# A change to a kernel

A Trainium2 kernel in raw Bass for eight cores. Each change is traced through the code before it is run; then its result is given, and at the end why.

## The inputs

From the reference program:

~~~python
kernel_name = 'mk_seq_preln_d1_jaxref_1024_51de8e'
def setup_inputs(seed: int = 0):
    np.random.seed(seed)
    _w = jnp.asarray
    def _L0_attn_setup():
        import jax, jax.numpy as jnp
        import numpy as np
        B, T, D = (1, 2048, 1024)
        H = 16
        HD = D // H
        WINDOW = 128
        NEG = -10000000000.0
        def _mask(t):
            i = jnp.arange(t)[:, None]
            j = jnp.arange(t)[None, :]
            return ((j <= i) & (j >= i - WINDOW)).astype(jnp.float32)
        def _genetic_fitness(g):
            t = g.shape[2]
            dot = jnp.einsum('bhid,bhjd->bhij', g, g)
            nrm = jnp.linalg.norm(g, axis=-1)
            corr = dot / (nrm[..., :, None] * nrm[..., None, :] + 1e-08)
            corr = jnp.nan_to_num(corr, nan=0.0, posinf=1.0, neginf=-1.0)
            m = _mask(t)[None, None]
            corr = corr * m
            corr = (corr + 1.0) / 2.0
            gene_means = jnp.mean(corr, axis=3)
            denom = gene_means + 0.5
            sum_inv = jnp.sum(1.0 / denom, axis=2, keepdims=True)
            gene_fitness = 1.0 / (denom * sum_inv)
            weighted = corr * gene_fitness[..., None]
            masked = weighted * m + (1.0 - m) * NEG
            return jax.nn.softmax(masked, axis=-1)
        key = jax.random.key(seed)
        ks = jax.random.split(key, 7)
        s = 1.0 / np.sqrt(D)
        return {'x': jax.random.normal(ks[0], (B, T, D), jnp.float32), 'Wg': jax.random.normal(ks[1], (D, D), jnp.float32) * s, 'bg': jax.random.normal(ks[2], (D,), jnp.float32) * 0.01, 'Wv': jax.random.normal(ks[3], (D, D), jnp.float32) * s, 'bv': jax.random.normal(ks[4], (D,), jnp.float32) * 0.01, 'Wo': jax.random.normal(ks[5], (D, D), jnp.float32) * s, 'bo': jax.random.normal(ks[6], (D,), jnp.float32) * 0.01}
    _L0_attn_in = _L0_attn_setup()
    def _L0_ffn_setup():
        import jax, jax.numpy as jnp
        import numpy as np
        import math
        BETA = 0.9
        THRESHOLD = 1.0
        NUM_STEPS = 5
        ALPHA = 2.0
        @jax.custom_vjp
        def spike_fn(u):
            return (u > 0).astype(u.dtype)
        def _spike_fwd(u):
            return (spike_fn(u), u)
        def _spike_bwd(u, g):
            s = jnp.pi / 2.0 * ALPHA * u
            return (g * (ALPHA / 2.0) / (1.0 + s * s),)
        spike_fn.defvjp(_spike_fwd, _spike_bwd)
        key = jax.random.key(seed)
        k1, k2, k3 = jax.random.split(key, 3)
        n_embd = 1024
        x = jax.random.normal(k1, (4, 2048, n_embd), dtype=jnp.float32)
        W_fc = jax.random.normal(k2, (4 * n_embd, n_embd), dtype=jnp.float32) / math.sqrt(n_embd)
        W_proj = jax.random.normal(k3, (n_embd, 4 * n_embd), dtype=jnp.float32) / math.sqrt(4 * n_embd)
        return {'x': x, 'W_fc': W_fc, 'W_proj': W_proj}
    _L0_ffn_in = _L0_ffn_setup()
    _d = {
        "L0_attn_x": _L0_attn_in["x"],
        "L0_attn_Wg": _L0_attn_in["Wg"],
        "L0_attn_bg": _L0_attn_in["bg"],
        "L0_attn_Wv": _L0_attn_in["Wv"],
        "L0_attn_bv": _L0_attn_in["bv"],
        "L0_attn_Wo": _L0_attn_in["Wo"],
        "L0_attn_bo": _L0_attn_in["bo"],
        "L0_ffn_W_fc": _L0_ffn_in["W_fc"],
        "L0_ffn_W_proj": _L0_ffn_in["W_proj"],
    }
    _x0 = _d["L0_attn_x"]
    _d["L0_attn_x"] = jax.random.normal(jax.random.fold_in(jax.random.key(seed), 1), (8, 2048, 1024), dtype=_x0.dtype)
    del _x0
    return _d
~~~

## The kernel

This version passes the check below. Parts that the changes do not touch are left out, as marked.

~~~python
import contextlib
import numpy as np
import ml_dtypes
import concourse.bass as bass
import concourse.mybir as mybir
F32 = mybir.dt.float32
BF16 = mybir.dt.bfloat16
AF = mybir.ActivationFunctionType
ALU = mybir.AluOpType
AX = mybir.AxisListType.X
T, D, H, HD, FF = 2048, 1024, 16, 64, 4096
NT = T // 128
NC = D // 128
NF = FF // 128
BLK = 12288
NX = 7
ND = 32
BETA, THRESHOLD, NUM_STEPS = 0.9, 1.0, 5
CONST_VALS = [0.0, 1.0, 1e-8, 1e-5]
def spike_count(y):
    one, beta = np.float32(THRESHOLD), np.float32(BETA)
    mem, n = np.float32(0.0), 0
    for _ in range(NUM_STEPS):
        reset = np.float32(1.0) if mem - one > 0 else np.float32(0.0)
        mem = np.float32(np.float32(np.float32(beta * mem) + y) - reset * one)
        n += 1 if mem - one > 0 else 0
    return n
def spike_thresholds():
    found = []
    for k in range(1, NUM_STEPS + 1):
        lo, hi = 0, int(np.float32(4.0).view(np.int32))
        while hi - lo > 1:
            mid = (lo + hi) // 2
            if spike_count(np.int32(mid).view(np.float32)) >= k:
                hi = mid
            else:
                lo = mid
        found.append(float(np.int32(lo).view(np.float32)))
    return found
def build_core():
    nc = bass.Bass("TRN2", target_bir_lowering=False)
    xin = nc.dram_tensor("xin", [T, D], F32, kind="ExternalInput")
    wgT = nc.dram_tensor("wgT", [D, D], F32, kind="ExternalInput")
    wvT = nc.dram_tensor("wvT", [D, D], F32, kind="ExternalInput")
    woT = nc.dram_tensor("woT", [D, D], F32, kind="ExternalInput")
    wfcT = nc.dram_tensor("wfcT", [D, FF], F32, kind="ExternalInput")
    wprojT = nc.dram_tensor("wprojT", [FF, D], F32, kind="ExternalInput")
    bgo = nc.dram_tensor("bgo", [2, D], F32, kind="ExternalInput")
    bvp = nc.dram_tensor("bvp", [128, NC], F32, kind="ExternalInput")
    identb = nc.dram_tensor("identb", [128, 128], BF16, kind="ExternalInput")
    onesf = nc.dram_tensor("onesf", [128, 128], F32, kind="ExternalInput")
    onesb = nc.dram_tensor("onesb", [128, 64], BF16, kind="ExternalInput")
    w64 = nc.dram_tensor("w64", [128, 128], BF16, kind="ExternalInput")
    band = nc.dram_tensor("band", [128, 1024], BF16, kind="ExternalInput")
    constsI = nc.dram_tensor("constsI", [128, 4], F32, kind="ExternalInput")
    out = nc.dram_tensor("out", [T, D], F32, kind="ExternalOutput")
    x2d = nc.dram_tensor("x2d", [T, D], F32)
    xtd = nc.dram_tensor("xtd", [NT, 128, D], BF16)
    es = contextlib.ExitStack()
    def sem(name):
        return es.enter_context(nc.semaphore("sem_" + name))
    KB = 1024
    base = (nc.sbuf_base + 63) // 64 * 64
    def at(name, off, n, dt):
        return nc.alloc_sbuf_tensor_at(name, [128, n], dt, offset=base + off)
    o = 0
    con_sb = at("con_sb", o, 4, F32)
    mv = at("mv", o + 32, 8, F32)
    st6 = [at(f"st6{i}", o + 64 + 64 * i, 12, F32) for i in range(2)]
    rstd = at("rstd", o + 192, 4, F32)
    lnv = at("lnv", o + 224, 4, F32)
# ... lines 72 to 79 left out
    onesb_sb = at("onesb_sb", o + 1088, 64, BF16)
    onesf_sb = at("onesf_sb", o + 1216, 128, F32)
    inv_sb = at("inv_sb", o + 1728, 256, F32)
    bvp_sb = at("bvp_sb", o + 2752, NC, F32)
    band_sb = at("band_sb", o + 2784, 1024, BF16)
    w64_sb = at("w64_sb", 4864, 128, BF16)
    bandm = at("bandm", 5120, 256, BF16)
    lni = at("lni", 5632, 32, F32)
    o = 5760
    bvrep = at("bvrep", o, 1024, BF16)
    bgB = at("bgB", o + 2 * KB, 1024, F32)
    cvec = at("cvec", o + 6 * KB, 1024, F32)
    xnTc = [at(f"xnT{i}", o + 6 * KB + 2 * KB * (i - 2), 1024, BF16) for i in range(2, 4)]
    cvh = at("cvh", o, 1024, BF16)
    frb = [at(f"frb{i}", o + 2 * KB * (i + 1), 512, F32) for i in range(3)]
    o += 10 * KB
    wo_sb = at("wo_sb", o, 8192, BF16)
    wpC = at("wpC", o, 8192, BF16)
    o += 16 * KB
    wg_sb = at("wg_sb", o, 8192, BF16)
    wv_sb = at("wv_sb", o + 16 * KB, 8192, BF16)
    wfcA = at("wfcA", o, 4 * 4096, BF16)
    o += 32 * KB
    R1 = at("R1", o, 4 * BLK, BF16)
    wfcB = at("wfcB", o, 4 * 4096, BF16)
    bo_sb = at("bo_sb", o + 2 * (3 * BLK + 8192 + 2048), 1024, F32)
    xe = [at(f"xe{i}", o + 2 * 3 * BLK + 4 * KB * i, 1024, F32) for i in range(4)]
    g_2 = at("g_2", o + 2 * 2 * BLK, 1024, F32)
    wpA = at("wpA", o + 32 * KB, 8 * 1024, BF16)
# ... lines 109 to 125 left out
    prod = at("prod", w, 1024, F32)
    w += 4 * KB
    gh2 = [at(f"gh2{i}", w + 2 * KB * i, 1024, BF16) for i in range(2)]
    w = o
    e_sb = [at(f"e{i}", w + 2 * KB * i, 1024, BF16) for i in range(4)]
    hB = at("hB", w, 8 * 512, BF16)
    w += 8 * KB
    pvT = [at(f"pvT{i}", w + 4 * KB * i, 2048, BF16) for i in range(2)]
    wpD = at("wpD", w, 4 * 1024, BF16)
    w += 8 * KB
    xr = [at(f"xr{i}", w + 4 * KB * i, 1024, F32) for i in range(2)]
    xT2b = at("xT2b", w, 4096, BF16)
    w += 8 * KB
    x2 = [at(f"x2{i}", w + 4 * KB * i, 1024, F32) for i in range(2)]
    x2r = [at(f"x2r{i}", w + 4 * KB * i, 1024, F32) for i in range(2)]
    w += 8 * KB
    rec = at("rec", w + 2 * KB, 512, F32)
    x2n = at("x2n", w + 4 * KB, 1024, BF16)
    xt2 = [at(f"xt2{i}", w + 6 * KB * i, 1024, BF16) for i in range(2)]
    ob = [at(f"ob{i}", w + 2 * KB * i, 512, F32) for i in range(3)]
    cnt = [at(f"cnt{i}", w + 6 * KB + KB * i, 512, BF16) for i in range(2)]
    w += 8 * KB
    xT2a = at("xT2a", w, 4096, BF16)
    xT2 = [xT2a, xT2b]
    esb = contextlib.ExitStack()
    psT = [esb.enter_context(nc.psum_tensor(f"psT{i}", [128, 1024], BF16)) for i in range(2)]
    esb.close()
    ps = es.enter_context(nc.psum_tensor("ps", [128, 4096], F32))
    def bank(k, n=1):
        return ps[:, 512 * k:512 * (k + n)]
    SB = [6, 2]
    FB = [6, 7, 2, 3]
    YB = [4, 0]
# ... lines 159 to 166 left out
    s_xe = [sem(f"xe{i}") for i in range(4)]
    s_bn, s_mv, s_lv, s_rs, s_xn = sem("bn"), sem("mv"), sem("lv"), sem("rs"), sem("xn")
    s_trx, s_xT = sem("trx"), sem("xT")
    s_G, s_g, s_sq, s_ssq = sem("G"), sem("g"), sem("sq"), sem("ssq")
    s_nm, s_id, s_bs, s_li = sem("nm"), sem("id"), sem("bs"), sem("li")
    s_lq, s_rq, s_gh = sem("lq"), sem("rq"), sem("gh")
    s_W, s_pw, s_ge, s_inv = sem("W"), sem("pw"), sem("ge"), sem("inv")
    s_g2 = sem("g2")
    s_tg = [sem(f"tg{i}") for i in range(3)]
    s_tg2 = [sem(f"tg2{i}") for i in range(2)]
    s_V, s_vev, s_bvr = sem("V"), sem("vev"), sem("bvr")
    s_Vh, s_vh = sem("Vh"), sem("vh")
    s_is, s_sm, s_scl, s_cm, s_cv = sem("is"), sem("sm"), sem("scl"), sem("cm"), sem("cv")
    s_S, s_e, s_m = sem("S"), sem("e"), sem("m")
    s_den, s_PV, s_ln, s_rec, s_pv = sem("den"), sem("PV"), sem("ln"), sem("rec"), sem("pv")
    s_xr = [sem("xr0"), sem("xr1")]
    s_O, s_x2, s_ch = sem("O"), sem("x2"), sem("ch")
    s_x2st = [sem("x2st0"), sem("x2st1")]
    s_mv2, s_bn2, s_lv2, s_rs2, s_x2n = (sem("mv2"), sem("bn2"), sem("lv2"), sem("rs2"),
                                         sem("x2n"))
    s_t2, s_xt2 = sem("t2"), sem("xt2")
    s_xst = [sem("xst0"), sem("xst1")]
    s_xT2 = {b: sem(f"xT2{b}") for b in range(1, 4)}
    s_F, s_r, s_h = sem("F"), sem("r"), sem("h")
    s_pj, s_y, s_c, s_o = sem("pj"), sem("y"), sem("c"), sem("o")
    s_x2r = [sem("x2r0"), sem("x2r1")]
    s_out = [sem(f"out{i}") for i in range(3)]
    for i, v in enumerate(CONST_VALS):
        nc.const_aps.register(F32, v, con_sb[:, i:i + 1])
    CST = [(onesb_sb, onesb), (bvp_sb, bvp), (w64_sb, w64)]
    N_CST = 16 * (1 + len(CST))
    TH = spike_thresholds()
    def gT(t, c, r0, n=1):
        a = BLK * (t // 4) + 512 * c + 128 * (t % 4)
        return R1[r0:r0 + 64, a:a + 128 * n]
    def g2T(t, c, r0, n=1):
        a = BLK * (t // 4) + 4096 + 512 * c + 128 * (t % 4)
        return R1[r0:r0 + 64, a:a + 128 * n]
    def turned(t, second):
        a = BLK * (t // 4) + (4096 if second else 0)
        return R1[:, a:a + 4096].rearrange("p (c q) -> p c q", c=NC)[
            :, :, 128 * (t % 4):128 * (t % 4) + 128]
    def vtile(t):
        a = BLK * (t // 4) + 8192 + 1024 * (t % 4)
        return R1[:, a:a + 1024]
    def by_head(tensor, off, row):
        return bass.AP(tensor, off, [[row, 128], [1, H], [0, HD]])
    def heads(ap):
        return ap.rearrange("p (h d) -> p h d", h=H)
    def wfc(k, f):
        src, kk = (wfcA, k) if k < 4 else (wfcB, k - 4)
        return src[:, 4096 * kk + 128 * f:4096 * kk + 128 * f + 128]
    def wproj(f, nh):
        for src, f0, f1 in ((wpA, 0, 8), (wpB, 8, 20), (wpC, 20, 28), (wpD, 28, 32)):
            if f0 <= f < f1:
                return src[:, 1024 * (f - f0) + 512 * nh:1024 * (f - f0) + 512 * nh + 512]
    def hid(f):
        return hA[:, 512 * f:512 * f + 512] if f < 24 else hB[:, 512 * (f - 24):512 * (f - 23)]
    def scores(u):
        ap = bank(SB[u % 2], 2).rearrange("p (a k) -> p a k", a=2)
        return ap[:, :, 128:512] if u < 8 else ap
    def shares(tensor, u):
        ap = tensor[:].rearrange("p (a k) -> p a k", a=2)
        return ap[:, :, 128:512] if u < 8 else ap
    def x_tile(t):
        return xe[t - 2] if 2 <= t < 6 else xa[t % 2]
    def wait_x(engine, t):
        if 2 <= t < 6:
            engine.wait_ge(s_xe[t - 2], 16)
        else:
            engine.wait_ge(s_x[t % 2], 16 * (t // 2 + 1 if t < 2 else t // 2 - 1))
    def gene_bank(t, nh):
        return {(1, 0): 1, (1, 1): 4, (2, 1): 5}.get((t, nh), 2 + nh)
    def gene_count(t, nh):
        return t + 1 + 3 * nh if t < 3 else 2 * t + nh + 1
    def gene_tile(t):
        return g_2 if t == 2 else g_sb[t % 2]
    V_ORDER = [(v, 0) for v in range(4)] + [(v, 1) for v in range(4)] + \
        [(v, nh) for v in range(4, NT - 3) for nh in range(2)]
    V_BEHIND = [0, 0, 0, 2, 3, 2, 2, 2, 2, 2, 2, 2, 2, 1, 1, 1]
    V_UNTIL = [sum(V_BEHIND[:t + 1]) for t in range(NT)]
    def values_at(t):
        return range(V_UNTIL[t] - V_BEHIND[t], V_UNTIL[t])
    def v_done(v):
        return V_ORDER.index((v, 1)) + 1
    def value_bank(i):
        return 4 + i % 2
    def wait_turned(engine, t, second):
        if second:
            engine.wait_ge(s_tg2[t % 2], 16 * (t // 2 + 1))
        else:
            engine.wait_ge(s_tg[t % 3], 16 * (t // 3 + 1))
    NB = 2 * (NT - 1) + 9 + 1
    def o_chunk(d):
        return d - 5 if 0 <= d - 5 < 2 * NT else None
    def x2_chunk(d):
        return d - 6 if 0 <= d - 6 < 2 * NT else None
    def at_step(d, first):
        return (d - first) // 2 if d >= first and (d - first) % 2 == 0 and \
            (d - first) // 2 < NT else None
    def early_f(d):
        return [2 * (d - ND), 2 * (d - ND) + 1] if d >= ND else []
    N_EARLY = 2 * (NB - ND)
    def unit_genes(engine, t):
        engine.wait_ge(s_rq, t + 1)
        if t >= 2:
            engine.wait_ge(s_gh, t)
        if t >= 3:
            engine.wait_ge(s_W, 2 * (t - 1))
            engine.wait_ge(s_g2, t - 2)
            wait_turned(engine, t - 3, False)
        engine.tensor_tensor(heads(ghat[t % 3][:]), heads(gene_tile(t)[:]),
                             by_head(rq, 16 * (t % 2), 32), ALU.mult).then_inc(s_gh, 1)
    def sync_program(sp):
        sp.dma_start(out=xa[0][:], in_=xin[0:128, :]).then_inc(s_x[0], 16)
        sp.dma_start(out=con_sb[:], in_=constsI[:]).then_inc(s_con, 16)
        sp.dma_start(out=ident_sb[:], in_=identb[:]).then_inc(s_id, 16)
        sp.dma_start(out=bgB[0:1, :], in_=bgo[0:1, :]).then_inc(s_bg, 16)
        sp.dma_start(out=onesf_sb[:], in_=onesf[:]).then_inc(s_bg, 16)
        sp.dma_start(out=xa[1][:], in_=xin[128:256, :]).then_inc(s_x[1], 16)
        sp.dma_start(out=xe[0][:], in_=xin[256:384, :]).then_inc(s_xe[0], 16)
        sp.dma_start(out=band_sb[:, 0:256], in_=band[:, 0:256]).then_inc(s_bd, 16)
        def load_x(t):
            sp.wait_ge(s_xn, t - 1)
            sp.dma_start(out=x_tile(t)[:], in_=xin[128 * t:128 * (t + 1), :]
                         ).then_inc(s_xe[t - 2] if t < 6 else s_x[t % 2], 16)
# ... lines 293 to 296 left out
        for t in range(2, NT + 2):
# ... lines 298 to 308 left out
            if 2 <= t <= NT + 1:
                q = t - 2
                sp.wait_ge(s_gh, q + 1)
                sp.dma_start_transpose(out=turned(q, False), in_=ghat[q % 3][:]
                                       ).then_inc(s_tg[q % 3], 16)
# ... lines 314 to 319 left out
        sp.dma_start_transpose(out=turned(NT - 1, True), in_=gh2[(NT - 1) % 2][:]
                               ).then_inc(s_tg2[(NT - 1) % 2], 16)
        def load_xr(tt):
            if tt >= 2:
                sp.wait_ge(s_x2, 2 * tt - 2)
            sp.dma_start(out=xr[tt % 2][:], in_=xin[128 * tt:128 * (tt + 1), :]
                         ).then_inc(s_xr[tt % 2], 16)
        def load_xT2(b):
            for i in range(2):
                sp.wait_ge(s_xst[i], 16 * 2 * b)
            if b >= 2:
                sp.wait_ge(s_F, NF * (b - 1))
            sp.dma_start(out=xT2[b % 2][:].rearrange("p (t k) -> p t k", t=4),
                         in_=xtd[4 * b:4 * b + 4, :, :].rearrange("t p k -> p t k")
                         ).then_inc(s_xT2[b], 16)
        def load_x2r(tt):
            if tt >= 2:
                sp.wait_ge(s_o, 2 * tt - 2)
            sp.wait_ge(s_x2st[tt % 2], 16 * (tt // 2 + 1))
            sp.dma_start(out=x2r[tt % 2][:], in_=x2d[128 * tt:128 * (tt + 1), :]
                         ).then_inc(s_x2r[tt % 2], 16)
        def store_xt(tt):
            sp.wait_ge(s_xt2, tt + 1)
            sp.dma_start(out=xtd[tt, :, :], in_=xt2[tt % 2][:]).then_inc(s_xst[tt % 2], 16)
        sp.wait_ge(s_V, 2 * NT - 4)
        sp.wait_ge(s_inv, NT)
        for t in range(NT - 3, NT):
            wait_turned(sp, t, False)
        for t in range(NT - 2, NT):
            wait_turned(sp, t, True)
        load_xr(0)
        load_xr(1)
        for tt in range(NT):
            sp.wait_ge(s_x2, 2 * tt + 2)
            if tt + 2 < NT:
                load_xr(tt + 2)
            sp.dma_start(out=x2d[128 * tt:128 * (tt + 1), :], in_=x2[tt % 2][:]
                         ).then_inc(s_x2st[tt % 2], 16)
            if tt - 1 >= 4:
                store_xt(tt - 1)
        store_xt(NT - 1)
        load_xT2(1)
        sp.wait_ge(s_x2n, NT)
        for i in range(2):
            sp.wait_ge(s_x2st[i], 16 * NT // 2)
        load_x2r(0)
        load_x2r(1)
        for tt in range(NT):
            if tt % 4 == 0 and tt // 4 + 2 < 4:
                load_xT2(tt // 4 + 2)
            for nh in range(2):
                n = 2 * tt + nh
                sp.wait_ge(s_o, n + 1)
                sp.dma_start(out=out[128 * tt:128 * (tt + 1), 512 * nh:512 * nh + 512],
                             in_=ob[n % 3][:]).then_inc(s_out[n % 3], 16)
            if tt + 2 < NT:
                load_x2r(tt + 2)
        for i in range(3):
            sp.wait_ge(s_out[i], 16 * len(range(i, 2 * NT, 3)))
    def gpsimd_program(gp):
        def load_cols(dst, src, nh, s):
            gp.dma_start(out=dst[:].rearrange("p (c d) -> p c d", c=NC)[:, :, 512 * nh:512 * nh + 512],
                         in_=src[:].rearrange("(c p) d -> p c d", p=128)[:, :, 512 * nh:512 * nh + 512]
                         ).then_inc(s, 16)
        for nh in range(2):
            load_cols(wg_sb, wgT, nh, s_wg[nh])
        gp.wait_ge(s_wg[1], 16)
        load_cols(wv_sb, wvT, 0, s_wv[0])
        gp.wait_ge(s_bd, 16)
        wait_x(gp, 3)
        wait_x(gp, 4)
        load_cols(wv_sb, wvT, 1, s_wv[1])
        def load_wfc(k):
            dst = wfcA[:, 4096 * k:4096 * (k + 1)] if k < 4 else wfcB[:, 4096 * (k - 4):4096 * (k - 3)]
            gp.dma_start(out=dst, in_=wfcT[128 * k:128 * (k + 1), :]).then_inc(s_wfc, 16)
        for t in range(NT):
            if t == NT - 1:
                gp.wait_ge(s_G, 2 * NT)
                load_wfc(0)
                load_wfc(1)
            if 5 <= t < 13:
                c = t - 5
                gp.dma_start(out=wo_sb[:, 1024 * c:1024 * c + 1024],
                             in_=woT[128 * c:128 * c + 128, :]).then_inc(s_wo, 16)
            if t == 0:
                unit_genes(gp, 2)
            elif 2 <= t < NT - 2:
                unit_genes(gp, t + 1)
            gp.wait_ge(s_inv, t + 1)
            gp.wait_ge(s_gh, t + 1)
            if t >= 2:
                wait_turned(gp, t - 2, True)
            gp.tensor_tensor(heads(gh2[t % 2][:]), heads(ghat[t % 3][:]),
                             by_head(inv_sb, H * t, 256), ALU.mult).then_inc(s_g2, 1)
        gp.wait_ge(s_PV, 4)
        gp.wait_ge(s_Vh, 4)
        load_wfc(2)
        gp.wait_ge(s_PV, 8)
        load_wfc(3)
        gp.wait_ge(s_PV, 12)
        load_wfc(4)
        gp.wait_ge(s_PV, 15)
        load_wfc(5)
        gp.wait_ge(s_PV, 18)
        load_wfc(6)
        gp.wait_ge(s_PV, 21)
        load_wfc(7)
        def load_wproj(dst, f0, f1, s):
            gp.dma_start(out=dst[:].rearrange("p (j d) -> p j d", d=1024),
                         in_=wprojT[128 * f0:128 * f1, :].rearrange("(j p) d -> p j d", p=128)
                         ).then_inc(s, 16)
        gp.wait_ge(s_PV, 28)
        load_wproj(wpA, 0, 8, s_wp[0])
        load_wproj(wpB, 8, 20, s_wp[1])
        gp.wait_ge(s_O, 2 * NT)
        load_wproj(wpC, 20, 28, s_wp[2])
        load_wproj(wpD, 28, 32, s_wp[3])
    def tensor_program(te):
        def turn(dst, src):
            for c in range(NC):
                mm = te.transpose(dst[:, 128 * c:128 * c + 128], src[:, 128 * c:128 * c + 128],
                                  ident_sb[:])
            return mm
        def turn_x(t):
            te.wait_ge(s_xn, t + 1)
            if t > 0:
                te.wait_ge(s_xT, t)
            turn(psT[0], xn[t % 2]).then_inc(s_trx, 1)
        def value_half(v, nh, at_bank):
            for k in range(NC):
                mm = te.matmul(bank(at_bank), xnT[v % NX][:, 128 * k:128 * k + 128],
                               wv_sb[:, 1024 * k + 512 * nh:1024 * k + 512 * nh + 512],
                               start=(k == 0), stop=(k == NC - 1))
            return mm
        def values(i):
            v, nh = V_ORDER[i]
            if v == 0:
                te.wait_ge(s_wv[nh], 16)
            if i < 2:
                te.wait_ge(s_g, gene_count(i + 1, 1))
            if i >= 2:
                te.wait_ge(s_vev, i - 1)
            value_half(v, nh, value_bank(i)).then_inc(s_V, 1)
        def last_values(v, nh):
            if v == NT - 3 and nh == 0:
                te.wait_ge(s_cv, 2)
            elif v == NT - 2:
                te.wait_ge(s_vev, 2 * NT - 5 + nh)
            elif v == NT - 1:
                te.wait_ge(s_vh, nh + 1)
            value_half(v, nh, nh).then_inc(s_Vh if v >= NT - 2 else s_V, 1)
        def genes(t, nh):
            if nh == 0:
                te.wait_ge(s_xT, t + 1)
            if t == 0:
                te.wait_ge(s_wg[nh], 16)
            elif t < 3 and nh == 1:
                te.wait_ge(s_bb, 1)
            elif t == 2:
                te.wait_ge(s_g, gene_count(0, 0))
            elif t == 3:
                te.wait_ge(s_g, (gene_count(2, 0), gene_count(0, 1))[nh])
            elif t > 3:
                te.wait_ge(s_g, gene_count(t - 1, nh))
            for k in range(NC):
                mm = te.matmul(bank(gene_bank(t, nh)), xnT[t % NX][:, 128 * k:128 * k + 128],
                               wg_sb[:, 1024 * k + 512 * nh:1024 * k + 512 * nh + 512],
                               start=(k == 0), stop=(k == NC - 1))
            mm.then_inc(s_G, 1)
        def window(q):
            te.wait_ge(s_gh, q + 1)
            if q == 0:
                te.wait_ge(s_bs, 1)
            for nh in range(2):
                if q > 0:
                    te.wait_ge(s_pw, 2 * q - 1 + nh)
                    te.matmul(bank(6 + nh), bandm[:, 0:128],
                              ghat[(q - 1) % 3][:, 512 * nh:512 * nh + 512],
                              start=True, stop=False)
                te.matmul(bank(6 + nh), bandm[:, 128:256],
                          ghat[q % 3][:, 512 * nh:512 * nh + 512],
                          start=(q == 0), stop=True).then_inc(s_W, 1)
        te.wait_ge(s_id, 16)
        turn_x(0)
        te.wait_ge(s_bg, 32)
        for nh in range(2):
            mm = te.matmul(bank(4 + nh), onesf_sb[0:1, :], bgB[0:1, 512 * nh:512 * nh + 512],
                           start=True, stop=True)
        mm.then_inc(s_bm, 1)
        def constant_row(nh):
            if nh == 0:
                te.wait_ge(s_xT, NT)
                te.wait_ge(s_bvr, 1)
                te.wait_ge(s_wo, 16 * NC)
            for c in range(NC):
                mm = te.matmul(bank(nh), bvrep[:, 128 * c:128 * c + 128],
                               wo_sb[:, 1024 * c + 512 * nh:1024 * c + 512 * nh + 512],
                               start=(c == 0), stop=(c == NC - 1))
            mm.then_inc(s_cm, 1)
        turn_x(1)
        genes(0, 0)
        turn_x(2)
        genes(1, 0)
        genes(2, 0)
        genes(0, 1)
        genes(1, 1)
        turn_x(3)
        genes(2, 1)
        genes(3, 0)
        genes(3, 1)
        window(0)
        window(1)
        values(0)
        turn_x(4)
        values(1)
        genes(4, 0)
        genes(4, 1)
        window(2)
        values(2)
        values(3)
        turn_x(5)
        values(4)
        genes(5, 0)
        genes(5, 1)
        window(3)
        turn_x(6)
        for i in values_at(5):
            values(i)
        window(4)
        for t in range(6, NT):
            genes(t, 0)
            genes(t, 1)
            if t + 1 < NT:
                turn_x(t + 1)
            window(t - 1)
            for i in values_at(t):
                values(i)
        constant_row(0)
        constant_row(1)
        window(NT - 1)
        values(2 * (NT - 4))
        values(2 * (NT - 4) + 1)
        te.wait_ge(s_inv, NT)
        te.matmul(ps[:, 512 * 6:512 * 6 + 256], onesf_sb[:], inv_sb[:],
                  start=True, stop=True).then_inc(s_is, 1)
        last_values(NT - 3, 0)
        def score(u):
# ... lines 567 to 580 left out
            if qa > 0:
                for a in range(2):
                    te.matmul(bank(b0 + a)[:, 0:128], gT(qa - 1, p, 64 * a), g2T(qa, p, 64 * a),
                              start=True, stop=True)
            for a in range(2):
                te.matmul(bank(b0 + a)[:, 128:384], gT(qa, p, 64 * a), g2T(qa, p, 64 * a, 2),
                          start=True, stop=True)
            for a in range(2):
                mm = te.matmul(bank(b0 + a)[:, 384:512], gT(qa + 1, p, 64 * a),
                               g2T(qa + 1, p, 64 * a), start=True, stop=True)
            mm.then_inc(s_S, 1)
# ... lines 592 to 597 left out
                def lhs(t, a):
                    if what == "ones":
                        return onesb_sb[:]
                    return vtile(t)[:, 128 * p + 64 * a:128 * p + 64 * a + 64]
# ... lines 602 to 615 left out
        def first_matrix(F):
# ... lines 617 to 628 left out
            for k in range(NC):
                if b == 0:
                    rhs = xT2a[:, 512 * k:512 * k + 512]
                else:
                    rhs = xT2[b % 2][:].rearrange("p (t k q) -> p t k q", t=4, k=NC)[:, :, k, :]
                mm = te.matmul(bank(FB[F % 4]), wfc(k, f), rhs, start=(k == 0),
                               stop=(k == NC - 1))
            mm.then_inc(s_F, 1)
        def second_matrix(b):
            for tti in range(4):
# ... lines 639 to 651 left out
                for f, nh in order:
                    if tti == 0 and nh == 0:
                        te.wait_ge(s_h, NF * b + f + 1)
                    if tt == 0 and nh == 0 and f in (0, 8, 20, 28):
                        te.wait_ge(s_wp[(0, 8, 20, 28).index(f)], 16)
                    mm = te.matmul(bank(y0 + nh), hid(f)[:, 128 * tti:128 * tti + 128],
                                   wproj(f, nh), start=(f == 0), stop=(f == NF - 1))
                    if f == NF - 1:
# ... lines 660 to 663 left out
        for d in range(NB):
            oc = o_chunk(d)
            if oc is not None:
# ... lines 667 to 674 left out
                if nh == 1 and tt >= 2:
                    te.wait_ge(s_xt2, tt - 1)
                te.matmul(bank(nh), w64_sb[:], cvh[:, 512 * nh:512 * nh + 512], start=True,
                          stop=False)
                for c in range(NC):
                    mm = te.matmul(bank(nh),
                                   pvT[g % 2][:, 256 * c + 128 * (tt % 2):256 * c + 128 * (tt % 2) + 128],
                                   wo_sb[:, 1024 * c + 512 * nh:1024 * c + 512 * nh + 512],
# ... lines 683 to 687 left out
            if tt is not None:
                te.wait_ge(s_x2n, tt + 1)
                te.wait_ge(s_x2, min(2 * NT, 2 * tt + 4))
                turn(psT[1], x2n).then_inc(s_t2, 1)
            if d < ND:
                if 2 * d + 3 < 2 * ND:
# ... lines 694 to 701 left out
                if d == 1:
                    te.wait_ge(s_vev, 2 * NT - 4)
                weigh(d, "ones", bank(5), s_den)
                if d > 0:
                    te.wait_ge(s_pv, d)
                weigh(d, "v", bank(4), s_PV)
            for f in early_f(d):
                first_matrix(f)
# ... lines 710 to 714 left out
    def vector_program(ve):
        def stats(t):
            src = x_tile(t)
            wait_x(ve, t)
            if t >= 2:
                ve.wait_ge(s_mv, t - 1)
            for i in range(2):
                ve.bn_stats(st6[t % 2][:, 6 * i:6 * i + 6], src[:, 512 * i:512 * i + 512]
                            ).then_inc(s_bn, 1)
            ve.wait_ge(s_bn, 2 * t + 2)
            ve.bn_aggr(mv[:, 2 * (t % 4):2 * (t % 4) + 2], st6[t % 2][:]).then_inc(s_mv, 1)
        def shift(t):
            m = mv[:, 2 * (t % 4):2 * (t % 4) + 1]
            ve.wait_ge(s_rs, t + 1)
            ve.scalar_tensor_tensor(m, m, -1.0, rstd[:, t % 4:t % 4 + 1], ALU.mult, ALU.mult
                                    ).then_inc(s_nm, 1)
        stats(0)
        shift(0)
        stats(1)
        shift(1)
        def added(t, nh):
            ve.wait_ge(s_G, gene_count(t, nh))
            if t > 2:
                ve.wait_ge(s_sq, t - 1)
                ve.wait_ge(s_gh, t - 1)
            ve.tensor_tensor(gene_tile(t)[:, 512 * nh:512 * nh + 512], bank(gene_bank(t, nh)),
                             bgB[:, 512 * nh:512 * nh + 512], ALU.add).then_inc(s_g, 1)
        def lengths(t):
            ve.wait_ge(s_sq, t + 1)
            ve.tensor_reduce(ssq[:, 16 * (t % 2):16 * (t % 2) + 16], heads(gsq[:]), AX, ALU.add
                             ).then_inc(s_ssq, 1)
        def products(q):
            for nh in range(2):
                ve.wait_ge(s_W, 2 * q + nh + 1)
                ve.wait_ge(s_ge, q)
                ve.tensor_tensor(prod[:, 512 * nh:512 * nh + 512], bank(6 + nh),
                                 ghat[q % 3][:, 512 * nh:512 * nh + 512], ALU.mult
                                 ).then_inc(s_pw, 1)
        def summed(q):
            ve.wait_ge(s_pw, 2 * q + 2)
            if q >= 2:
                ve.wait_ge(s_inv, q - 1)
            ve.tensor_reduce(gene[:, 16 * (q % 2):16 * (q % 2) + 16], heads(prod[:]), AX, ALU.add
                             ).then_inc(s_ge, 1)
        stats(2)
        shift(2)
        ve.wait_ge(s_bb, 1)
        added(0, 0)
        added(1, 0)
        stats(3)
        added(2, 0)
        shift(3)
        added(0, 1)
        ve.wait_ge(s_bd, 16)
        ve.tensor_scalar(bandm[:], band_sb[:, 0:256], 1.0 / (2 * T), None, ALU.mult
                         ).then_inc(s_bs, 1)
        added(1, 1)
        lengths(0)
        added(2, 1)
        unit_genes(ve, 0)
        lengths(1)
        stats(4)
        unit_genes(ve, 1)
        shift(4)
        added(3, 0)
        added(3, 1)
        lengths(2)
        products(0)
        summed(0)
        products(1)
        summed(1)
        stats(5)
        lengths(3)
        shift(5)
        added(4, 0)
        added(4, 1)
        products(2)
        summed(2)
        for t in range(4, NT + 1):
            if t + 2 < NT:
                stats(t + 2)
            if 4 < t < NT:
                added(t, 0)
                added(t, 1)
            if t + 2 < NT:
                shift(t + 2)
            if t == 4:
                lengths(t)
            products(t - 1)
            if 4 < t < NT:
                lengths(t)
            if t != NT - 1:
                summed(t - 1)
            if t == NT - 1:
                unit_genes(ve, t)
                summed(t - 1)
            if t == NT - 5:
# ... lines 812 to 816 left out
        for nh in range(2):
            ve.wait_ge(s_cm, nh + 1)
            if nh == 0:
                ve.wait_ge(s_V, v_done(NT - 5))
            ve.tensor_tensor(cvec[:, 512 * nh:512 * nh + 512], bank(nh),
                             bo_sb[:, 512 * nh:512 * nh + 512], ALU.add).then_inc(s_cv, 1)
        ve.wait_ge(s_is, 1)
# ... lines 824 to 833 left out
        def scaled(u):
            g, p = u // 8, u % 8
            if g % 2 == 0 and u < 2 * ND:
                if p == 0:
                    for t in range(2 * g, 2 * g + 4):
                        wait_turned(ve, t, False)
                a = BLK * (g // 2) + 512 * p
                ve.tensor_scalar(R1[:, a:a + 512], R1[:, a:a + 512], scale2[:, p:p + 1], None,
                                 ALU.mult).then_inc(s_scl, 1)
        for u in range(4):
            scaled(u)
        def masked(u):
            ve.wait_ge(s_e, u + 1)
            e = shares(e_sb[u % 4], u)
            ve.tensor_tensor(e, e, shares(band_sb, u), ALU.mult).then_inc(s_m, 1)
        def squared(F):
            b, f = F // NF, F % NF
            ve.wait_ge(s_r, F + 1)
            if f == 0 and b > 0:
                ve.wait_ge(s_pj, 8 * b)
            ve.tensor_tensor(hid(f), frb[F % 3][:], frb[F % 3][:], ALU.mult).then_inc(s_h, 1)
        for d in range(NB):
            if d < ND:
                masked(2 * d)
                masked(2 * d + 1)
                scaled(2 * d + 4)
                scaled(2 * d + 5)
            oc = x2_chunk(d)
            if oc is not None:
                tt, nh = oc // 2, oc % 2
                ve.wait_ge(s_O, oc + 1)
                ve.wait_ge(s_xr[tt % 2], 16 * (tt // 2 + 1))
                if tt >= 2:
                    ve.wait_ge(s_x2st[tt % 2], 16 * (tt // 2))
                ve.tensor_tensor(x2[tt % 2][:, 512 * nh:512 * nh + 512], bank(nh),
                                 xr[tt % 2][:, 512 * nh:512 * nh + 512], ALU.add).then_inc(s_x2, 1)
            for f in early_f(d - 1):
                squared(f)
            if 0 < d <= ND:
                q = d - 1
                g = q // 4
                if q == 0:
                    ve.wait_ge(s_V, 2 * NT - 4)
                elif q == 4:
                    ve.wait_ge(s_Vh, 4)
                ve.wait_ge(s_rec, q + 1)
                ve.wait_ge(s_PV, q + 1)
                if g >= 2 and q % 4 == 0:
                    ve.wait_ge(s_O, 4 * (g - 1))
                ve.tensor_tensor(pvT[g % 2][:, 512 * (q % 4):512 * (q % 4) + 512], bank(4), rec[:],
                                 ALU.mult).then_inc(s_pv, 1)
            if 1 <= d <= 4:
# ... lines 886 to 888 left out
                ve.tensor_copy(vtile(NT - 2 + n // 2)[:, 512 * (n % 2):512 * (n % 2) + 512],
                               bank(n % 2)).then_inc(s_vh, 1)
            if d == 2:
                ve.tensor_copy(cvh[:], cvec[:]).then_inc(s_ch, 1)
            if d == 3:
                ve.wait_ge(s_ch, 1)
                ve.tensor_tensor(cvh[64:128, :], cvec[64:128, :], cvh[64:128, :], ALU.subtract
                                 ).then_inc(s_ch, 1)
            tt = at_step(d, 7)
            if tt is not None:
                ve.wait_ge(s_x2, 2 * tt + 2)
                if tt >= 2:
                    ve.wait_ge(s_mv2, tt - 1)
                else:
                    ve.wait_ge(s_mv, NT)
                for i in range(2):
                    ve.bn_stats(st6[tt % 2][:, 6 * i:6 * i + 6], x2[tt % 2][:, 512 * i:512 * i + 512]
                                ).then_inc(s_bn2, 1)
                ve.wait_ge(s_bn2, 2 * tt + 2)
                ve.bn_aggr(mv[:, 2 * (tt % 4):2 * (tt % 4) + 2], st6[tt % 2][:]).then_inc(s_mv2, 1)
            tt = at_step(d, 8)
            if tt is not None:
                ve.wait_ge(s_rs2, tt + 1)
                if tt > 0:
                    ve.wait_ge(s_t2, tt)
                ve.tensor_scalar(x2n[:], x2[tt % 2][:], mv[:, 2 * (tt % 4):2 * (tt % 4) + 1],
                                 rstd[:, tt % 4:tt % 4 + 1], ALU.subtract, ALU.mult
                                 ).then_inc(s_x2n, 1)
        def spikes(tt, nh):
            n = 2 * tt + nh
            y = bank(YB[tt % 2] + nh)
            ve.wait_ge(s_pj, n + 1)
            ve.tensor_scalar(cnt[n % 2][:], y, TH[0], None, ALU.is_gt).then_inc(s_c, 1)
            for k in range(1, NUM_STEPS):
                ve.wait_ge(s_c, 4 * n + k)
                if k == 1 and n > 0:
                    ve.wait_ge(s_o, n)
                op = ve.scalar_tensor_tensor(cnt[(n + k) % 2][:], y, TH[k], cnt[(n + k - 1) % 2][:],
                                             ALU.is_gt, ALU.add)
                op.then_inc(s_c if k < NUM_STEPS - 1 else s_y, 1)
            ve.wait_ge(s_y, n + 1)
            ve.wait_ge(s_x2r[tt % 2], 16 * (tt // 2 + 1))
            if n >= 3:
                ve.wait_ge(s_out[n % 3], 16 * (n // 3))
            ve.scalar_tensor_tensor(ob[n % 3][:], cnt[(n + NUM_STEPS - 1) % 2][:], 1.0 / NUM_STEPS,
                                    x2r[tt % 2][:, 512 * nh:512 * nh + 512], ALU.mult, ALU.add
                                    ).then_inc(s_o, 1)
# ... lines 936 to 948 left out
    def scalar_program(sc):
        sc.wait_ge(s_con, 16)
        def rstd_of(t, s_in, s_mid, s_done):
            sc.wait_ge(s_in, t + 1)
            sc.activation(lnv[:, t % 4:t % 4 + 1], mv[:, 2 * (t % 4) + 1:2 * (t % 4) + 2], AF.Ln,
                          bias=1e-5).then_inc(s_mid, 1)
            sc.wait_ge(s_mid, t + 1)
            sc.activation(rstd[:, t % 4:t % 4 + 1], lnv[:, t % 4:t % 4 + 1], AF.Exp, scale=-0.5
                          ).then_inc(s_done, 1)
        def out_x(t):
            sc.wait_ge(s_trx, t + 1)
            if t >= NX:
                sc.wait_ge(s_V, v_done(t - NX))
            sc.activation(xnT[t % NX][:], psT[0][:], AF.Identity).then_inc(s_xT, 1)
        def out_v(i):
            v, nh = V_ORDER[i]
            sc.wait_ge(s_V, i + 1)
            sc.activation(vtile(v)[:, 512 * nh:512 * nh + 512], bank(value_bank(i)),
                          AF.Identity).then_inc(s_vev, 1)
        def normed(t):
            sc.wait_ge(s_nm, t + 1)
            if t >= 2:
                sc.wait_ge(s_trx, t - 1)
            sc.activation(xn[t % 2][:], x_tile(t)[:], AF.Identity,
                          bias=mv[:, 2 * (t % 4):2 * (t % 4) + 1], scale=rstd[:, t % 4:t % 4 + 1]
                          ).then_inc(s_xn, 1)
        rstd_of(0, s_mv, s_lv, s_rs)
        normed(0)
        out_x(0)
        rstd_of(1, s_mv, s_lv, s_rs)
        normed(1)
        sc.wait_ge(s_bm, 1)
        sc.activation(bgB[:], bank(4, 2), AF.Identity).then_inc(s_bb, 1)
        def unit(t):
            sc.wait_ge(s_ssq, t + 1)
            sc.activation(lnq[:], ssq[:, 16 * (t % 2):16 * (t % 2) + 16], AF.Ln, bias=1e-8
                          ).then_inc(s_lq, 1)
            sc.wait_ge(s_lq, t + 1)
            sc.activation(rq[:, 16 * (t % 2):16 * (t % 2) + 16], lnq[:], AF.Exp, scale=-0.5
                          ).then_inc(s_rq, 1)
        def inverse(q):
            ln = lni[:, 16 * (q % 2):16 * (q % 2) + 16]
            sc.wait_ge(s_ge, q + 1)
            sc.activation(ln, gene[:, 16 * (q % 2):16 * (q % 2) + 16], AF.Ln, bias=1.0
                          ).then_inc(s_li, 1)
            sc.wait_ge(s_li, q + 1)
            sc.activation(inv_sb[:, H * q:H * (q + 1)], ln, AF.Exp, scale=-1.0
                          ).then_inc(s_inv, 1)
        def squares(t):
            sc.wait_ge(s_g, gene_count(t, 1))
            if t > 0:
                sc.wait_ge(s_ssq, t)
            sc.activation(gsq[:], gene_tile(t)[:], AF.Square).then_inc(s_sq, 1)
        out_x(1)
        rstd_of(2, s_mv, s_lv, s_rs)
        normed(2)
        out_x(2)
        rstd_of(3, s_mv, s_lv, s_rs)
        normed(3)
        squares(0)
        out_x(3)
        unit(0)
        squares(1)
        unit(1)
        squares(2)
        rstd_of(4, s_mv, s_lv, s_rs)
        normed(4)
        unit(2)
        out_x(4)
        out_v(0)
        squares(3)
        out_v(1)
        inverse(0)
        inverse(1)
        rstd_of(5, s_mv, s_lv, s_rs)
        normed(5)
        unit(3)
        out_v(2)
        squares(4)
        out_v(3)
        out_x(5)
        inverse(2)
        rstd_of(6, s_mv, s_lv, s_rs)
        normed(6)
        out_v(4)
        unit(4)
        inverse(3)
        for t in range(5, NT):
            if t + 2 < NT:
                rstd_of(t + 2, s_mv, s_lv, s_rs)
            if t + 1 < NT:
                out_x(t + 1)
            squares(t)
            if t + 2 < NT:
                normed(t + 2)
            unit(t)
            inverse(t - 1)
            for i in values_at(t):
                out_v(i)
        inverse(NT - 1)
        out_v(2 * (NT - 4))
        out_v(2 * (NT - 4) + 1)
        def last_v(nh):
            sc.wait_ge(s_V, 2 * (NT - 3) + nh + 1)
            sc.activation(vtile(NT - 3)[:, 512 * nh:512 * nh + 512], bank(nh), AF.Identity
                          ).then_inc(s_vev, 1)
        def exps(u):
            sc.wait_ge(s_S, u + 1)
            if u == 0:
                sc.wait_ge(s_xn, NT)
            if u >= 4:
                sc.wait_ge(s_PV, u // 2 - 1)
            sc.activation(shares(e_sb[u % 4], u), scores(u), AF.Exp).then_inc(s_e, 1)
        def relu(F):
            sc.wait_ge(s_F, F + 1)
            if F >= 3:
                sc.wait_ge(s_h, F - 2)
            sc.activation(frb[F % 3][:], bank(FB[F % 4]), AF.Relu).then_inc(s_r, 1)
        def out_t(tt):
            sc.wait_ge(s_t2, tt + 1)
            if tt < 4:
                dst = xT2a[:].rearrange("p (c q) -> p c q", c=NC)[:, :, 128 * tt:128 * tt + 128]
                sc.activation(dst, psT[1][:].rearrange("p (c q) -> p c q", c=NC), AF.Identity
                              ).then_inc(s_xt2, 1)
            else:
                if tt >= 6:
                    sc.wait_ge(s_xst[tt % 2], 16 * ((tt - 4) // 2))
                sc.activation(xt2[tt % 2][:], psT[1][:], AF.Identity).then_inc(s_xt2, 1)
        for d in range(NB):
            if d < ND:
# ... lines 1079 to 1085 left out
            if 0 < d <= ND:
# ... lines 1087 to 1090 left out
                else:
# ... lines 1092 to 1094 left out
                    sc.wait_ge(s_g2, NT)
                sc.activation(rec[:], bank(5), AF.Ln).then_inc(s_ln, 1)
                sc.wait_ge(s_ln, q + 1)
                sc.activation(rec[:], rec[:], AF.Exp, scale=-1.0).then_inc(s_rec, 1)
            tt = at_step(d, 8)
            if tt is not None:
                rstd_of(tt, s_mv2, s_lv2, s_rs2)
            if d >= ND - 1 and at_step(d, 9) is not None:
                out_t(at_step(d, 9))
            for f in early_f(d):
                relu(f)
        for F in range(N_EARLY, 4 * NF):
# ... lines 1107 to 1114 left out
def prep_inputs(xb, Wg, bg, Wv, bv, Wo, bo, W_fc, W_proj):
# ... lines 1116 to 1120 left out
    return {
# ... lines 1122 to 1133 left out
        "band": np.tile(band, (1, 4)).astype(bf),
        "constsI": np.tile(np.array([CONST_VALS], dtype=f32), (128, 1)),
    }
from concourse.bass_utils import run_bass_kernel_spmd
def kernel(L0_attn_x, L0_attn_Wg, L0_attn_bg, L0_attn_Wv, L0_attn_bv,
# ... lines 1139 to 1145 left out
    for c in range(8):
        m = dict(base)
        m["xin"] = x[c]
        in_maps.append(m)
    nc = build_core()
    res = run_bass_kernel_spmd(nc, in_maps, core_ids=list(range(8)))
# ... lines 1152 to 1154 left out
~~~

## The check

Each version is built for the chip and then run in the instruction-level simulator with its race detector on. The run must end, and the outputs must be finite and agree with the reference within bounds. A version can fail by a data race, a semaphore race, a deadlock, NaN or inf, wrong values, a read of memory that it has not written, or a refusal by the build. The simulator fills memory that was never written with NaN and refuses most reads of bytes that still belong to an earlier tile.

## Change 1, to the kernel above

~~~diff
--- before.py
+++ after.py
@@ -91,6 +91,7 @@
     cvec = at("cvec", o + 6 * KB, 1024, F32)
     xnTc = [at(f"xnT{i}", o + 6 * KB + 2 * KB * (i - 2), 1024, BF16) for i in range(2, 4)]
     cvh = at("cvh", o, 1024, BF16)
+    x2c = at("x2c", o + 2 * KB, 1024, F32)
     frb = [at(f"frb{i}", o + 2 * KB * (i + 1), 512, F32) for i in range(3)]
     o += 10 * KB
     wo_sb = at("wo_sb", o, 8192, BF16)
@@ -137,6 +138,7 @@
     xT2b = at("xT2b", w, 4096, BF16)
     w += 8 * KB
     x2 = [at(f"x2{i}", w + 4 * KB * i, 1024, F32) for i in range(2)]
+    x2.append(x2c)
     x2r = [at(f"x2r{i}", w + 4 * KB * i, 1024, F32) for i in range(2)]
     w += 8 * KB
     rec = at("rec", w + 2 * KB, 512, F32)
@@ -181,7 +183,7 @@
     s_den, s_PV, s_ln, s_rec, s_pv = sem("den"), sem("PV"), sem("ln"), sem("rec"), sem("pv")
     s_xr = [sem("xr0"), sem("xr1")]
     s_O, s_x2, s_ch = sem("O"), sem("x2"), sem("ch")
-    s_x2st = [sem("x2st0"), sem("x2st1")]
+    s_x2st = [sem(f"x2st{i}") for i in range(3)]
     s_mv2, s_bn2, s_lv2, s_rs2, s_x2n = (sem("mv2"), sem("bn2"), sem("lv2"), sem("rs2"),
                                          sem("x2n"))
     s_t2, s_xt2 = sem("t2"), sem("xt2")
@@ -256,6 +258,9 @@
             engine.wait_ge(s_tg2[t % 2], 16 * (t // 2 + 1))
         else:
             engine.wait_ge(s_tg[t % 3], 16 * (t // 3 + 1))
+    X2_AT = [tt % 3 for tt in range(12)] + [0, 1, 0, 1]
+    def x2_stores(tt):
+        return 16 * X2_AT[:tt + 1].count(X2_AT[tt])
     NB = 2 * (NT - 1) + 9 + 1
     def o_chunk(d):
         return d - 5 if 0 <= d - 5 < 2 * NT else None
@@ -269,7 +274,7 @@
     N_EARLY = 2 * (NB - ND)
     def unit_genes(engine, t):
         engine.wait_ge(s_rq, t + 1)
-        if t >= 2:
+        if t > 0:
             engine.wait_ge(s_gh, t)
         if t >= 3:
             engine.wait_ge(s_W, 2 * (t - 1))
@@ -335,7 +340,7 @@
         def load_x2r(tt):
             if tt >= 2:
                 sp.wait_ge(s_o, 2 * tt - 2)
-            sp.wait_ge(s_x2st[tt % 2], 16 * (tt // 2 + 1))
+            sp.wait_ge(s_x2st[X2_AT[tt]], x2_stores(tt))
             sp.dma_start(out=x2r[tt % 2][:], in_=x2d[128 * tt:128 * (tt + 1), :]
                          ).then_inc(s_x2r[tt % 2], 16)
         def store_xt(tt):
@@ -353,15 +358,15 @@
             sp.wait_ge(s_x2, 2 * tt + 2)
             if tt + 2 < NT:
                 load_xr(tt + 2)
-            sp.dma_start(out=x2d[128 * tt:128 * (tt + 1), :], in_=x2[tt % 2][:]
-                         ).then_inc(s_x2st[tt % 2], 16)
+            sp.dma_start(out=x2d[128 * tt:128 * (tt + 1), :], in_=x2[X2_AT[tt]][:]
+                         ).then_inc(s_x2st[X2_AT[tt]], 16)
             if tt - 1 >= 4:
                 store_xt(tt - 1)
         store_xt(NT - 1)
         load_xT2(1)
         sp.wait_ge(s_x2n, NT)
-        for i in range(2):
-            sp.wait_ge(s_x2st[i], 16 * NT // 2)
+        for tt in range(11, NT):
+            sp.wait_ge(s_x2st[X2_AT[tt]], x2_stores(tt))
         load_x2r(0)
         load_x2r(1)
         for tt in range(NT):
@@ -402,7 +407,8 @@
                 gp.dma_start(out=wo_sb[:, 1024 * c:1024 * c + 1024],
                              in_=woT[128 * c:128 * c + 128, :]).then_inc(s_wo, 16)
             if t == 0:
-                unit_genes(gp, 2)
+                for first in range(3):
+                    unit_genes(gp, first)
             elif 2 <= t < NT - 2:
                 unit_genes(gp, t + 1)
             gp.wait_ge(s_inv, t + 1)
@@ -526,15 +532,15 @@
         turn_x(3)
         genes(2, 1)
         genes(3, 0)
+        window(0)
         genes(3, 1)
-        window(0)
+        turn_x(4)
         window(1)
         values(0)
-        turn_x(4)
-        values(1)
         genes(4, 0)
         genes(4, 1)
         window(2)
+        values(1)
         values(2)
         values(3)
         turn_x(5)
@@ -771,20 +777,18 @@
         added(1, 1)
         lengths(0)
         added(2, 1)
-        unit_genes(ve, 0)
         lengths(1)
         stats(4)
-        unit_genes(ve, 1)
+        lengths(2)
         shift(4)
+        products(0)
         added(3, 0)
         added(3, 1)
-        lengths(2)
-        products(0)
         summed(0)
         products(1)
+        lengths(3)
+        stats(5)
         summed(1)
-        stats(5)
-        lengths(3)
         shift(5)
         added(4, 0)
         added(4, 1)
@@ -863,9 +867,9 @@
                 tt, nh = oc // 2, oc % 2
                 ve.wait_ge(s_O, oc + 1)
                 ve.wait_ge(s_xr[tt % 2], 16 * (tt // 2 + 1))
-                if tt >= 2:
-                    ve.wait_ge(s_x2st[tt % 2], 16 * (tt // 2))
-                ve.tensor_tensor(x2[tt % 2][:, 512 * nh:512 * nh + 512], bank(nh),
+                if tt >= 3:
+                    ve.wait_ge(s_x2st[X2_AT[tt]], x2_stores(tt) - 16)
+                ve.tensor_tensor(x2[X2_AT[tt]][:, 512 * nh:512 * nh + 512], bank(nh),
                                  xr[tt % 2][:, 512 * nh:512 * nh + 512], ALU.add).then_inc(s_x2, 1)
             for f in early_f(d - 1):
                 squared(f)
@@ -902,7 +906,7 @@
                 else:
                     ve.wait_ge(s_mv, NT)
                 for i in range(2):
-                    ve.bn_stats(st6[tt % 2][:, 6 * i:6 * i + 6], x2[tt % 2][:, 512 * i:512 * i + 512]
+                    ve.bn_stats(st6[tt % 2][:, 6 * i:6 * i + 6], x2[X2_AT[tt]][:, 512 * i:512 * i + 512]
                                 ).then_inc(s_bn2, 1)
                 ve.wait_ge(s_bn2, 2 * tt + 2)
                 ve.bn_aggr(mv[:, 2 * (tt % 4):2 * (tt % 4) + 2], st6[tt % 2][:]).then_inc(s_mv2, 1)
@@ -911,7 +915,7 @@
                 ve.wait_ge(s_rs2, tt + 1)
                 if tt > 0:
                     ve.wait_ge(s_t2, tt)
-                ve.tensor_scalar(x2n[:], x2[tt % 2][:], mv[:, 2 * (tt % 4):2 * (tt % 4) + 1],
+                ve.tensor_scalar(x2n[:], x2[X2_AT[tt]][:], mv[:, 2 * (tt % 4):2 * (tt % 4) + 1],
                                  rstd[:, tt % 4:tt % 4 + 1], ALU.subtract, ALU.mult
                                  ).then_inc(s_x2n, 1)
         def spikes(tt, nh):
@@ -1012,19 +1016,19 @@
         unit(1)
         squares(2)
         rstd_of(4, s_mv, s_lv, s_rs)
+        unit(2)
         normed(4)
-        unit(2)
         out_x(4)
+        squares(3)
         out_v(0)
-        squares(3)
+        inverse(0)
+        unit(3)
+        rstd_of(5, s_mv, s_lv, s_rs)
+        inverse(1)
+        normed(5)
         out_v(1)
-        inverse(0)
-        inverse(1)
-        rstd_of(5, s_mv, s_lv, s_rs)
-        normed(5)
-        unit(3)
+        squares(4)
         out_v(2)
-        squares(4)
         out_v(3)
         out_x(5)
         inverse(2)
@@ -1061,6 +1065,8 @@
             sc.activation(shares(e_sb[u % 4], u), scores(u), AF.Exp).then_inc(s_e, 1)
         def relu(F):
             sc.wait_ge(s_F, F + 1)
+            if F == 0:
+                sc.wait_ge(s_x2st[2], x2_stores(11))
             if F >= 3:
                 sc.wait_ge(s_h, F - 2)
             sc.activation(frb[F % 3][:], bank(FB[F % 4]), AF.Relu).then_inc(s_r, 1)
~~~

### Trace

1. The diff in order:
 - `x2c`: 4 KiB at o+2 KB, over `bgB`, `frb[0]` and `frb[1]`; appended as `x2[2]`.
 - `s_x2st` grows to three semaphores; `X2_AT` and `x2_stores` give slots and counts.
 - `unit_genes`: the `s_gh` wait applies for t > 0.
 - Sync: x2 stores, `load_x2r` waits and the drain use the new counts.
 - GpSimd: runs `unit_genes` 0, 1, 2 at t == 0.
 - Tensor: `window(0)`, `turn_x(4)` and `values(1)` move.
 - Vector: loses `unit_genes(ve, 0)` and `(ve, 1)`; `lengths`, `products`, `stats` reordered; x2 accesses use `X2_AT`.
 - Scalar: the early sequence is reordered; `relu(0)` waits `s_x2st[2]`.

2. Slots and counts. `X2_AT` is 0,1,2 four times, then 0,1,0,1. tt=3 waits `x2_stores(3) - 16` = 16 on slot 0, the store of tile 0. tt=11 waits 48 on slot 2, tile 8. tt=12 waits 64 on slot 0 (0,3,6,9), tt=14 waits 80 (tile 12 included), and tt=15 waits 80 on slot 1. Can two stores on one semaphore be in flight and mix increments? Store 14 is issued after `s_x2` ≥ 30, which follows Vector's wait for store 12, so they cannot. The drain over tt 11..15 waits 64, 80, 80, 96, 96, which are reached.

3. `x2c` against `bgB`. Its first write is chunk 4 at d=10. `bgB` is last read by Vector's `added(15, 1)`, whose `s_g` increment leads through scalar's `squares(15)` and `unit(15)` to Vector's own `unit_genes(ve, 15)`, before d=0. Scalar's write of `bgB` was awaited through `s_bb`. `cvec` starts at o+6 KB and `cvh` ends at o+2 KB, so neither overlaps.

4. `x2c` against `frb`. Tile 11 is written at d=28 and 29, read by `bn_stats` at d=29 and by the `x2n` instruction at d=30. `relu(0)` runs at scalar's d=32. Does it follow the `x2n` read, and not only the store? At d=31 scalar runs `out_t(at_step(31, 9))` = `out_t(11)`, waiting `s_t2` ≥ 12. The twelfth turn comes after tensor's `te.wait_ge(s_x2n, tt + 1)` with tt=11. The store is covered by `s_x2st[2]` ≥ 64. `relu(1)` follows on the same engine. Sync's store 11 needs `s_x2` ≥ 24 from d=29 and the earlier `store_xt(9)`, so there is no cycle.

5. The hunk of `unit_genes` and the move to GpSimd. The operands `ghat`, `g_sb`/`g_2` and `rq` are in SBUF, so the engine may touch them. GpSimd waits `s_rq` ≥ 1, then `s_rq` ≥ 2 with `s_gh` ≥ 1, then `s_rq` ≥ 3 with `s_gh` ≥ 2. Counts for `s_gh` stay one per tile.
 GpSimd reaches these only after `wait_x(gp, 3)` and `wait_x(gp, 4)`. Could x4 be loaded behind a sync wait for `s_gh`? The calls of `load_x` are among the left-out lines, so that point is not decided here.

6. Who may overwrite what the moved instructions read? Tile 0 and tile 2 share `rq[:, 0:16]`, because the index is `16 * (t % 2)`. The reader is GpSimd's `by_head(rq, 16 * (t % 2), 32)` at t=0. The next writer is scalar's `unit(2)`, ending in `sc.activation(rq[:, 16 * (t % 2):...], lnq[:], AF.Exp, scale=-0.5)`. It waits `s_ssq` ≥ 3 and `s_lq` ≥ 3. Before the change, Vector ran `unit_genes(ve, 0)` and `(ve, 1)` ahead of `lengths(2)`, and `unit_genes(ve, 1)` was followed by further Vector work before `s_ssq` reached 3. Does another chain now join `s_ssq` = 3 to GpSimd's completion of tile 0?
 - Vector up to `lengths(2)`: `added(0..2, nh)` has t ≤ 2, so `if t > 2: ... ve.wait_ge(s_gh, t - 1)` is skipped. `lengths(0)`, `lengths(1)`, `stats(4)` wait `s_sq`, `s_xe[2]`, `s_mv`, `s_bn`. `lengths(2)` waits `s_sq` ≥ 3.
 - Scalar up to `unit(2)`: `squares(2)` waits `s_g` ≥ 6 and `s_ssq` ≥ 2; `rstd_of(4)` waits `s_mv` ≥ 5. No `s_gh`.
 - Tensor: `genes(2, 1)` supplies the last `s_G` needed and is issued before `window(0)`, the first tensor wait on `s_gh`.
 - Sync: only the load of x4 could feed `stats(4)`. GpSimd itself waits for x4 before `unit_genes(gp, 0)`, so that load cannot follow tile 0's completion in any running order.
 So nothing orders GpSimd's read of `rq[:, 0:16]` before scalar's write. `s_rq` orders only the write of tile 0 before the read. The Trainium skill's overview page says engines run in parallel and synchronize only through semaphores, so none closes this.

7. Same question for tiles 1 and 3. `unit(3)` writes `rq[:, 16:32]` after `squares(3)`, which needs `s_g` ≥ 8 from `added(3, 1)`, and that waits `s_gh` ≥ 2. Tile 1 is covered. `unit(4)` follows `added(4, ·)` with `s_gh` ≥ 3. `g_sb[0]` is rewritten by `added(4, ·)` under the same wait, and `g_sb[1]` by `added(3, ·)` under `s_gh` ≥ 2. Only tile 0 against `unit(2)` stays open.

8. The reordered queues. `window(0)` needs `s_gh` ≥ 1 and `s_bs`; both come without `genes(3, 1)`. Vector's `products(0)` then supplies `s_pw` for `window(1)`. `turn_x(4)` needs `normed(4)`, after `unit(2)`, whose inputs come from `genes(2, 1)`. `squares(3)` needs `added(3, 1)`, fed by `genes(3, 1)`. `values(1)` waits `s_g` ≥ 6; `window(2)` ahead of it waits `s_pw` ≥ 4 from `products(1)`, which needs only `window(1)` and `summed(0)`. `inverse(1)` comes after `rstd_of(5)`, and Vector has `stats(5)` before `summed(1)`, so both advance. `out_v(1)` waits `s_V` ≥ 2 and precedes `squares(4)`; tensor can issue `values(1)` without `squares(4)`. No cycle shows in the printed lines.

9. `ssq[:, 0:16]`: `lengths(2)` waits `s_sq` ≥ 3, and `squares(2)` follows `unit(0)`, whose `Ln` read had to finish for `s_lq` ≥ 1. Closed.

10. Weighing. The x2 triple buffering holds, including the overlay on `frb`. The fault is the lost order between `unit_genes` of tile 0, now on GpSimd, and scalar's `unit(2)` overwriting `rq[:, 0:16]`. It is missing on every schedule, even where the times happen to fall well apart, and it comes early in the run. A hang through the unseen position of the x4 load is a lesser possibility. The forecast is a data race on `rq`.

Verdict before the run: it fails with a data race (chance of passing: 6 in 100).

### Result

The version failed with a data race.

~~~text
RaceCondition: Single-core race (core 0)
WRITE(rq_51) without proper synchronization with prior op READ(rq_51) which is Pool instruction #9, but this WRITE is only synchronized with Pool instructions through #4.
Prior Instruction I-476 :  PL TensorTensor out=[dt.bfloat16@ghat0_103_set:[[1024, 128], [1, 1024]]] in=[dt.float32@g0_100_set:[[1024, 128], [1, 1024]], dt.float32@rq_51_set:[[32, 128], [1, 16], [0, 64]]] op=AluOpType.mult  update:S[sem_gh]++1
Current Instruction I-7521 : ACT Activation out=[dt.float32@rq_51_set:[[32, 128], [1, 16]]] in=[dt.float32@lnq_52_set:[[16, 128], [1, 16]], 0, -0.5, 0] func=ActivationFunctionType.Exp  update:S[sem_rq]++1
~~~

## Trying a fix

Step 6 found this fault. The WRITE, I-7521, is scalar's `Exp` in `unit(2)`. The READ, I-476 (Pool instruction #9), is `unit_genes(gp, 0)`, reading `rq` while writing `ghat0`. Synchronization through Pool #4 stops short of it. The write needs `s_gh` ≥ 1.

~~~diff
--- before.py
+++ after.py
@@ -989,4 +989,6 @@
                           ).then_inc(s_lq, 1)
             sc.wait_ge(s_lq, t + 1)
+            if t >= 2:
+                sc.wait_ge(s_gh, t - 1)
             sc.activation(rq[:, 16 * (t % 2):16 * (t % 2) + 16], lnq[:], AF.Exp, scale=-0.5
                           ).then_inc(s_rq, 1)
~~~

`unit(t)` now waits for the reader of tile t-2 before overwriting its half of `rq`. For t = 2, `s_gh` ≥ 1 needs only `unit(0)` and GpSimd's earlier loads; `lengths(2)` already follows x4 through `stats(4)`, so no cycle shows. Later waits repeat what `added` ensures. Increments of `s_gh` are chained, so counts stay ordered. The remaining risk is a fault in the reordered queues or the `x2c` overlay that this race hid. Chance of passing: 85 in 100.

The patched version passed the check.

The patched version passed and was not run on a chip. The pass confirms that the reported race is gone and that the reordered queues do not hang in the simulator. The patch cures the fault and keeps the whole change. It gives up the overlap of tile 0's multiply on GpSimd with the `Exp` in `unit(2)` and with what scalar runs behind it; the `Ln` may still run ahead. From tile 3 on, the wait repeats an order that `added` gives.

## Why change 1 failed

The deciding rule is in the Trainium skill's overview page: engines run in parallel and synchronize only through semaphores. In the passing kernel Vector itself ran the reads of tiles 0 and 1 before `lengths(2)`, which also stood after `added(3, 0)` and `added(3, 1)`, whose `ve.wait_ge(s_gh, t - 1)` asks for `s_gh` ≥ 2. That ordered `s_ssq` = 3 after the reads of tiles 0 and 1. Change 1 moves these reads to GpSimd and `lengths(2)` ahead of those waits, so no path is left from tile 0's read to the write in `unit(2)`. A chip could mix tile 2's factors into tile 0 (not run).

The trace in hindsight. The forecast was right. Step 6 decided it, by searching the paths into `unit(2)` for a wait on `s_gh`. It named the order of the passing kernel's Vector queue, but not the `s_gh` ≥ 2 wait in `added(3, 0)`, which also stood ahead of `lengths(2)` there and would have covered the reads on GpSimd.

Recounted, these hold: in step 2 the x2 waits 16, 48, 64, 80, 80 and the drain 64, 80, 80, 96, 96; in step 4 `relu(0)` at d=32 behind `s_t2` ≥ 12; in step 7 `s_g` ≥ 8 for `squares(3)`.

Step 5 left the position of the x4 load open because its lines are left out. The patched version's pass settles in the simulator that this order does not hang, and that the `x2c` overlay of steps 3 and 4 raises no race there.

To carry over. When a reader of a reused buffer moves to another engine or queues are reordered, follow the next writer of the same bytes back to a wait that comes after that reader's completion, and check that a wait which carried the order indirectly, here the one in `added(3, 0)`, still stands ahead of the signal.
